# A change to a kernel

A Trainium2 kernel in Tile for eight cores. Each change is traced through the code before it is run; then its result is given, and at the end why.

## The inputs

From the reference program:

~~~python
kernel_name = 'mk_prb_d1_jaxref_r4_38bd3c'
_drawn_inputs = setup_float32
def setup_float32(seed: int=0):
    np.random.seed(seed)
    _w = jnp.asarray
    def _L0_attn_setup():
        import jax, jax.numpy as jnp
        import numpy as np
        K_FACTOR = 0.5
        key = jax.random.key(0)
        k1, k2, k3, k4 = jax.random.split(key, 4)
        B, S, H, I = (1, 512, 1024, 2752)
        x = jax.random.normal(k1, (B, S, H), dtype=jnp.float32)
        w_gate = jax.random.normal(k2, (I, H), dtype=jnp.float32) * 0.02
        w_up = jax.random.normal(k3, (I, H), dtype=jnp.float32) * 0.02
        w_down = jax.random.normal(k4, (H, I), dtype=jnp.float32) * 0.02
        return {'x': x, 'w_gate': w_gate, 'w_up': w_up, 'w_down': w_down}
    _L0_attn_in = _L0_attn_setup()
    def _L0_ffn_setup():
        import jax, jax.numpy as jnp
        import numpy as np
        HID, INT, LAT, NE, K = (1024, 2048, 512, 8, 2)
        LN_EPS = 1e-05
        def _layernorm(x, gamma, beta):
            mu = jnp.mean(x, axis=-1, keepdims=True)
            var = jnp.var(x, axis=-1, keepdims=True)
            return (x - mu) * jax.lax.rsqrt(var + LN_EPS) * gamma + beta
        key = jax.random.key(0)
        ks = jax.random.split(key, 8)
        s = lambda d: 1.0 / np.sqrt(d)
        return {'hidden_states': jax.random.normal(ks[0], (4, 512, HID), jnp.float32), 'gate_w': jax.random.normal(ks[1], (HID, NE), jnp.float32) * s(HID), 'up_w': jax.random.normal(ks[2], (HID, INT), jnp.float32) * s(HID), 'down_w': jax.random.normal(ks[3], (INT, HID), jnp.float32) * s(INT), 'fc1_w': jax.random.normal(ks[4], (HID, LAT), jnp.float32) * s(HID), 'fc2_w': jax.random.normal(ks[5], (LAT, HID), jnp.float32) * s(LAT), 'expert_w': jax.random.normal(ks[6], (LAT, LAT), jnp.float32), 'ln_gamma': jnp.ones((HID,), jnp.float32), 'ln_beta': jnp.zeros((HID,), jnp.float32)}
    _L0_ffn_in = _L0_ffn_setup()
    _d = {'L0_attn_x': _L0_attn_in['x'], 'L0_attn_w_gate': _L0_attn_in['w_gate'], 'L0_attn_w_up': _L0_attn_in['w_up'], 'L0_attn_w_down': _L0_attn_in['w_down'], 'L0_ffn_gate_w': _L0_ffn_in['gate_w'], 'L0_ffn_up_w': _L0_ffn_in['up_w'], 'L0_ffn_down_w': _L0_ffn_in['down_w'], 'L0_ffn_fc1_w': _L0_ffn_in['fc1_w'], 'L0_ffn_fc2_w': _L0_ffn_in['fc2_w'], 'L0_ffn_expert_w': _L0_ffn_in['expert_w'], 'L0_ffn_ln_gamma': _L0_ffn_in['ln_gamma'], 'L0_ffn_ln_beta': _L0_ffn_in['ln_beta']}
    _x0 = _d['L0_attn_x']
    _d['L0_attn_x'] = jax.random.normal(jax.random.fold_in(jax.random.key(0), 1), (4, 512, 1024), dtype=_x0.dtype)
    del _x0
    return _d
def setup_float32(seed=0):
    import zlib
    import numpy as np
    out = dict(_drawn_inputs(seed))
    spreads = {'L0_ffn_ln_gamma': (1.0, 0.2), 'L0_ffn_ln_beta': (0.0, 0.1)}
    factors = {}
    for name, (base, spread) in spreads.items():
        noise = np.random.default_rng([zlib.crc32(name.encode()), seed]).standard_normal(out[name].shape)
        drawn = base * np.exp(spread * noise) if base else spread * noise
        out[name] = jnp.asarray(drawn.astype(out[name].dtype))
    for name, factor in factors.items():
        out[name] = (out[name] * factor).astype(out[name].dtype)
    return out
def setup_inputs():
    return {k: jnp.asarray(v).astype(jnp.bfloat16) for k, v in setup_float32(0).items()}
~~~

## The kernel

This version passes the check below.

~~~python
from concourse import mybir
import concourse.bass as bass
from concourse.libnrt import PhysicalAddress, get_dma_mask_from_physical, logical_to_physical_core_id
AF = mybir.ActivationFunctionType
ALU = mybir.AluOpType
BF = mybir.dt.bfloat16
F32 = mybir.dt.float32
I16 = mybir.dt.int16
KB = 1024
I_DIM = 2752
NCH = 22
KEEP0 = 1376
FIRST, SECOND = 1, 0
PARTS = (
    (FIRST, 0, 512),
    (FIRST, 512, 512),
    (SECOND, 0, 256),
    (SECOND, 256, 256),
    (SECOND, 512, 256),
    (SECOND, 768, 128),
    (SECOND, 896, 64),
    (SECOND, 960, 64),
)
STORES = [(t, lo, 256) for t in (FIRST, SECOND) for lo in range(0, 1024, 256)]
NCHUNKS = [(0, 256), (256, 256), (512, 512), (1024, 512), (1536, 512), (2048, 512), (2560, 192)]
GP = [(0, 256), (256, 256), (512, 512), (1024, 512), (1536, 512), (2048, 512), (2560, 192)]
DP = [(0, 8), (8, 15), (15, 22)]
UP = [(2560, 192), (0, 256), (256, 512), (768, 512), (1280, 512), (1792, 512), (2304, 256)]
NWARM = 30
GROUPS = [list(range(8))]
def input_shard_spec():
    a8 = ("core_a", "core_b", "hbm")
    return {
        "L0_attn_x": (("core_a", "core_b"), "hbm", None),
        "L0_attn_w_gate": (None, a8),
        "L0_attn_w_up": (None, a8),
        "L0_attn_w_down": (a8, None),
        "L0_ffn_fc1_w": (a8, None),
    }
def kernel(tc, ins, outs):
    nc = tc.nc
    x_d = ins["L0_attn_x"][0, :, :].rearrange("(t p) h -> p t h", p=128)
    with tc.sbuf_pool(name="arena", bufs=1) as ar, tc.sbuf_pool(name="small", bufs=1) as sm, tc.psum_pool(
        name="mm", bufs=8
    ) as pm, tc.manual_schedule():
        gT = ar.tile([128, 8, I_DIM + 8], BF, name="gT", offset=0)
        dT = ar.tile([128, 8, NCH, 128], BF, name="dT", offset=0)
        uT = ar.tile([128, 8, I_DIM], BF, name="uT", offset=44 * KB)
        fin = ar.tile([128, 2, 8, 1024], BF, name="fin", offset=44 * KB)
        y = ar.tile([128, 2, 1024], F32, name="y", offset=76 * KB)
        upw = ar.tile([128, 8, 2048], BF, name="upw", offset=88 * KB)
        dnw = [ar.tile([128, 4, 1024], BF, name="dnw%d" % i, offset=(88 + 8 * i) * KB) for i in range(4)]
        fold = ar.tile([128, 8, 512], BF, name="fold", offset=56 * KB)
        fold_r = ar.tile([128, 512], BF, name="fold_r", offset=64 * KB)
        fc2 = ar.tile([128, 4, 1024], BF, name="fc2", offset=48 * KB)
        sfd = ar.tile([128, 2 * NCH + 7, 128], BF, name="sfd", offset=128 * KB)
        SO = (0, NCH + 1)
        sT = [sfd[:, o : o + NCH, :] for o in SO]
        f_T = sfd[:, 2 * NCH + 1 : 2 * NCH + 5, :]
        S0 = 128 * KB + 256 * (2 * NCH + 7)
        W5 = 5632
        AB = 2 * I_DIM
        s_s = ar.tile([128, NCH * 128 + 128], BF, name="s0", offset=S0)
        s_f = ar.tile([128, NCH * 128 + 768], BF, name="s1", offset=S0 + W5 + 256)
        s_t = [s_s, s_f]
        u_x = [s_s[:, 2816:2944], s_f[:, 3456:3584]]
        rl = ar.tile([128, 2, 512], BF, name="rl", offset=S0 + W5 + 256)
        S0 += 256 + 1536
        ab = [ar.tile([128, I_DIM], BF, name="ab%d" % t, offset=S0 + 2 * W5 + t * AB) for t in range(2)]
        pT = ar.tile([128, NCH, 256], BF, name="pT", offset=S0 + 2 * W5 + 2 * AB)
        junk = [ar.tile([128, I_DIM], BF, name="junk%d" % t, offset=S0 + 4 * W5 + (2 + t) * AB) for t in range(2)]
        gam = ar.tile([128, 1024], BF, name="gam", offset=124 * KB)
        bet = ar.tile([128, 1024], BF, name="bet", offset=126 * KB)
        g_T = ar.tile([128, I_DIM], BF, name="g_T", offset=S0 + 4 * W5 + 3 * AB)
        u_T = ar.tile([128, I_DIM], BF, name="u_T", offset=S0 + 4 * W5 + 4 * AB)
        d_T = ar.tile([128, NCH, 128], BF, name="d_T", offset=S0 + 4 * W5 + 4 * AB)
        R0 = S0 + 5 * W5 + 4 * AB
        xT = ar.tile([128, 8, 256], BF, name="xT", offset=R0)
        hT = ar.tile([128, 16, 256], BF, name="hT", offset=R0 + 4 * KB)
        exw = ar.tile([128, 4, 512], BF, name="exw", offset=116 * KB)
        eo = ar.tile([128, 4, 256], BF, name="eo", offset=84 * KB)
        x1 = ar.tile([128, 2, 1024], BF, name="x1", offset=120 * KB)
        xn = ar.tile([128, 2, 1024], BF, name="xn", offset=S0 + 2 * W5 + AB)
        idn = sm.tile([128, 128], BF, name="idn")
        ones = sm.tile([128, 128], BF, name="ones")
        G0 = S0 + 4 * W5 + 2 * AB
        diag = ar.tile([128, 128], BF, name="diag", offset=G0)
        thrB = [ar.tile([128, 128], BF, name="thrB%d" % t, offset=G0 + 256 * (t + 1)) for t in range(2)]
        mhalf = sm.tile([128, 1], F32, name="mhalf")
        st = sm.tile([128, 2, 2, 6], F32, name="st")
        mv = sm.tile([128, 2, 2], F32, name="mv")
        rstd = sm.tile([128, 2], F32, name="rstd")
        mean = sm.tile([128, 2, 2], F32, name="mean")
        rs = sm.tile([128, 2], F32, name="rs")
        rs2 = sm.tile([128, 2], F32, name="rs2")
        lg = sm.tile([128, 2, 8], F32, name="lg")
        t8 = sm.tile([128, 2, 8], F32, name="t8")
        rw = sm.tile([128, 2], F32, name="rw")
        cand = sm.tile([128, 1], F32, name="cand")
        cnt = sm.tile([128, 1], F32, name="cnt")
        okb = sm.tile([128, 1], F32, name="okb")
        nb = sm.tile([128, 1], F32, name="nb")
        asum = sm.tile([128, 1], F32, name="asum")
        q = sm.tile([128, 1], F32, name="q")
        scr = sm.tile([128, 16], BF, name="scr")
        thr = [sm.tile([128, 1], I16, name="thr%d" % t) for t in range(2)]
        def after(first, load):
            tc.add_manual_dep(
                load.ins,
                first.ins.name,
                mybir.DependencyInfo(mybir.DependencyClass.Sync, mybir.DependencyReason.DATA),
                reason="behind the exchange",
            )
        upw_d = ins["L0_ffn_up_w"][:, :].rearrange("(c p) f -> p c f", p=128)
        def upw_load(lo, n, c=0, cn=8):
            return nc.sync.dma_start(out=upw[:, c : c + cn, lo : lo + n], in_=upw_d[:, c : c + cn, lo : lo + n])
        for t in range(2):
            for h in range(2):
                nc.sync.dma_start(out=x1[:, t, 512 * h : 512 * h + 512], in_=x_d[:, t, 512 * h : 512 * h + 512])
        upw_load(0, 256)
        upw_load(256, 256)
        upw_load(512, 256)
        upw_load(768, 256)
        upw_load(1024, 256)
        nc.sync.dma_start_transpose(out=g_T[:, None, :], in_=ins["L0_attn_w_gate"][:, :])
        upw_load(1280, 256)
        def mm_tile():
            return pm.tile([128, 512], F32, name="mmp")
        def tr_tile():
            return pm.tile([128, 8, 128], BF, name="mmp")
        nc.gpsimd.memset(ones[:], 1.0)
        nc.gpsimd.memset(idn[:], 0.0)
        nc.gpsimd.affine_select(
            out=idn[:], in_=idn[:], pattern=[[-1, 128]], compare_op=ALU.not_equal, fill=1.0, base=0, channel_multiplier=1
        )
        nc.gpsimd.memset(mhalf[:], -0.5)
        nc.vector.memset(cand[:], 16384.0)
        nc.vector.memset(nb[:], 0.5 - 16384.0)
        def bn(src, t, c):
            nc.vector.bn_stats(out=st[:, t, c, :], in_=src[:, t, 512 * c : 512 * c + 512])
        def ln_scale(t, dst):
            r = dst[:, t : t + 1]
            nc.vector.bn_aggr(out=mv[:, t, :], in_=st[:, t, :, :])
            nc.gpsimd.tensor_scalar(out=r, in0=mv[:, t, 1:2], scalar1=1e-5, scalar2=None, op0=ALU.add)
            nc.gpsimd.tensor_tensor(out=r, in0=r, in1=mhalf[:], op=ALU.pow)
        def ln_norm(dst, src, t, lo=0, hi=1024, op1=ALU.mult):
            nc.vector.tensor_scalar(
                out=dst[:, t, lo:hi],
                in0=src[:, t, lo:hi],
                scalar1=mv[:, t, 0:1],
                scalar2=rstd[:, t : t + 1],
                op0=ALU.subtract,
                op1=op1,
            )
        warm = mm_tile()
        for i in range(NWARM):
            nc.tensor.matmul(warm[:, 0:128], lhsT=ones[:], rhs=ones[:], start=(i == 0), stop=(i == NWARM - 1))
        def x_sum(t, h):
            sl = slice(512 * h, 512 * h + 512)
            m = mean[:, t, h : h + 1]
            if t == 0:
                nc.vector.tensor_scalar(
                    out=xn[:, t, sl],
                    in0=x1[:, t, sl],
                    scalar1=1.0 / 1024,
                    scalar2=None,
                    op0=ALU.mult,
                    op1=ALU.add,
                    accum_out=m,
                )
            else:
                nc.scalar.activation(out=xn[:, t, sl], in_=x1[:, t, sl], func=AF.Copy, scale=1.0 / 1024, accum_out=m)
        def x_center(t, h):
            sl = slice(512 * h, 512 * h + 512)
            nc.vector.tensor_scalar(
                out=xn[:, t, sl],
                in0=x1[:, t, sl],
                scalar1=mean[:, t, 0:1],
                scalar2=mean[:, t, 1:2],
                op0=ALU.subtract,
                op1=ALU.subtract,
            )
        def x_transpose(t, h):
            tp = tr_tile()
            for c in range(4):
                k = 128 * (4 * h + c)
                nc.tensor.transpose(tp[:, c, :], xn[:, t, k : k + 128], idn[:])
            ev = nc.vector.tensor_copy if (t, h) == (1, 0) else nc.scalar.copy
            ev(out=xT[:, 4 * h : 4 * h + 4, 128 * t : 128 * t + 128], in_=tp[:, 0:4, :])
        for t in range(2):
            for h in range(2):
                x_sum(t, h)
        for t in range(2):
            for h in range(2):
                x_center(t, h)
        for t in range(2):
            for h in range(2):
                x_transpose(t, h)
        for t in range(2):
            bn(x1, t, 0)
            bn(x1, t, 1)
            ln_scale(t, rs)
        nc.gpsimd.tensor_tensor(out=rs2[:], in0=rs[:], in1=rs[:], op=ALU.mult)
        def gcast(cc, k, dst, src, o, n):
            inc = cc.remote_dma_broadcast_einops(
                dst[:, :, o : o + n], src[:, o : o + n], remote_sem=cc.sems[k], repeat="R p f -> S p R f"
            )
            cc.wait_inc(cc.sems[k], inc, acquire=[dst[:, :, o : o + n]])
        with tc.collective(replica_groups=GROUPS, shared_outs=[gT[:, :, 0:I_DIM]], sems=len(GP)) as cc:
            for i, (o, n) in enumerate(GP):
                gcast(cc, i, gT, g_T, o, n)
        g_in = nc.gpsimd.tensor_copy(out=scr[:, 0:11], in_=gT[:, 0, 0:I_DIM:256])
        def up_mm(ps, j, b, lo, n, cs=range(8), at=None):
            at = 256 * b if at is None else at
            i = 2 * j + b
            for c in cs:
                nc.tensor.matmul(
                    ps[:, at + lo : at + lo + n],
                    lhsT=upw[:, c, 128 * i : 128 * i + 128],
                    rhs=xT[:, c, lo : lo + n],
                    start=(c == 0),
                    stop=(c == 7),
                )
        def up_out(ps, j):
            a = nc.scalar.activation(out=rl[:, j % 2, :], in_=ps[:], func=AF.Relu)
            nc.vector.tensor_tensor(
                out=hT[:, 2 * j : 2 * j + 2, :].rearrange("p a b -> p (a b)"), in0=ps[:], in1=rl[:, j % 2, :], op=ALU.mult
            )
            return a
        lo_c, hi_c = range(4), range(4, 8)
        for j in range(8):
            if j == 0:
                early = [mm_tile() for b in range(2)]
                for lo in range(0, 256, 128):
                    for cs in (lo_c, hi_c):
                        for b in range(2):
                            up_mm(early[b], 0, b, lo, 128, cs, 0)
                for b, ps in enumerate(early):
                    r = rl[:, 0, 256 * b : 256 * b + 256]
                    nc.scalar.activation(out=r, in_=ps[:, 0:256], func=AF.Relu)
                    nc.vector.tensor_tensor(out=hT[:, b, :], in0=ps[:, 0:256], in1=r, op=ALU.mult)
                continue
            ps = mm_tile()
            for b in range(2):
                up_mm(ps, j, b, 0, 256)
            a = up_out(ps, j)
            if j == 2:
                after(a, upw_load(1536, 256))
                upw_load(1792, 256)
                nc.sync.dma_start(
                    out=gT[:, :, I_DIM : I_DIM + 8], in_=ins["L0_ffn_gate_w"][:, :].rearrange("(c p) f -> p c f", p=128)
                )
        def proj(t, w, o, n):
            ps = mm_tile()
            for c in range(8):
                nc.tensor.matmul(
                    ps[:, 0:n],
                    lhsT=xT[:, c, 128 * t : 128 * t + 128],
                    rhs=w[:, c, o : o + n],
                    start=(c == 0),
                    stop=(c == 7),
                )
            return ps
        def gate(t, k):
            o, n = NCHUNKS[k]
            ps = proj(t, gT, o, n if n > 192 else 200)
            if n == 192:
                nc.vector.tensor_copy(out=lg[:, t, :], in_=ps[:, 192:200])
            for lo, m, at in ((0, n, o),) if n > 192 else ((0, 192, o), (128, 64, o + 192)):
                a = nc.scalar.activation(out=s_t[t][:, at : at + m], in_=ps[:, lo : lo + m], func=AF.Silu, scale=rs[:, t : t + 1])
            nc.vector.tensor_scalar(
                out=ab[t][:, o : o + n].bitcast(I16),
                in0=s_t[t][:, o : o + n].bitcast(I16),
                scalar1=0x7FFF,
                scalar2=None,
                op0=ALU.bitwise_and,
            )
            return a
        def d_search(t):
            bit = 16384
            while bit >= 1:
                nc.vector.tensor_scalar(
                    out=junk[0][:].bitcast(I16),
                    in0=ab[t][:].bitcast(I16),
                    scalar1=cand[:],
                    scalar2=None,
                    op0=ALU.is_lt,
                    op1=ALU.add,
                    accum_out=cnt[:],
                )
                nc.vector.tensor_scalar(
                    out=okb[:], in0=cnt[:], scalar1=float(KEEP0), scalar2=float(bit), op0=ALU.is_le, op1=ALU.mult
                )
                last = bit == 1
                nc.vector.scalar_tensor_tensor(
                    out=thr[t][:] if last else cand[:],
                    in0=okb[:],
                    scalar=-1.0 if last else -bit / 2.0,
                    in1=cand[:],
                    op0=ALU.add,
                    op1=ALU.add,
                )
                bit //= 2
                yield
        def a_search(t):
            bit = 16384
            while bit >= 1:
                nc.scalar.activation(
                    out=junk[1][:], in_=ab[t][:].bitcast(I16), func=AF.Sign, bias=nb[:], scale=1.0, accum_out=asum[:]
                )
                nc.scalar.activation(out=q[:], in_=asum[:], func=AF.Sign, bias=1.0, scale=1.0)
                if bit > 1:
                    nc.scalar.activation(out=nb[:], in_=q[:], func=AF.Identity, bias=nb[:], scale=-bit / 2.0)
                bit //= 2
                yield
        ds, as_ = d_search(FIRST), a_search(SECOND)
        def dstep(n=1):
            for _ in range(n):
                next(ds, None)
        def astep(n=1):
            for _ in range(n):
                next(as_, None)
        for k in range(3):
            sent = gate(SECOND, k)
            gate(FIRST, k)
        for k in range(3, 7):
            gate(SECOND, k)
        astep()
        gate(FIRST, 3)
        astep()
        gate(FIRST, 4)
        gate(FIRST, 5)
        gate(FIRST, 6)
        def after_u(load):
            after(u_in, load)
        dnw_d = ins["L0_ffn_down_w"][:, :].rearrange("(c p) f -> p c f", p=128)
        def dnw_load(i):
            return nc.sync.dma_start(out=dnw[i][:], in_=dnw_d[:, 4 * i : 4 * i + 4, :])
        after(sent, dnw_load(0))
        after(g_in, nc.sync.dma_start_transpose(out=u_T[:, None, :], in_=ins["L0_attn_w_up"][:, :]))
        nc.sync.dma_start(out=exw[:], in_=ins["L0_ffn_expert_w"][:, :].rearrange("(c p) f -> p c f", p=128))
        nc.sync.dma_start(out=s_f[:, 2816:3328], in_=ins["L0_ffn_fc1_w"][:, :])
        for at in (3328, 3392):
            nc.sync.dma_start(out=s_f[:, at : at + 64], in_=ins["L0_attn_w_down"][:, 2688:2752])
        with tc.collective(replica_groups=GROUPS, shared_outs=[uT[:]], sems=len(UP)) as cc:
            for i, (o, n) in enumerate(UP):
                gcast(cc, i, uT, u_T, o, n)
        u_in = nc.gpsimd.tensor_copy(out=scr[:, 0:6], in_=uT[:, 0, 200:I_DIM:500])
        def u_rows(ps, i, at):
            for c in range(8):
                nc.tensor.matmul(
                    ps[:, at : at + 256],
                    lhsT=uT[:, c, 128 * i : 128 * i + 128],
                    rhs=xT[:, c, :],
                    start=(c == 0),
                    stop=(c == 7),
                )
        for jj in range(-1, 10):
            ps = mm_tile()
            if jj < 0:
                for t in range(2):
                    for c in range(8):
                        nc.tensor.matmul(
                            ps[:, 256 + 64 * t : 320 + 64 * t],
                            lhsT=xT[:, c, 128 * t : 128 * t + 128],
                            rhs=uT[:, c, 2688:2752],
                            start=(c == 0),
                            stop=(c == 7),
                        )
                u_rows(ps, 20, 0)
                for t in range(2):
                    for at in (0, 64):
                        nc.scalar.copy(out=u_x[t][:, at : at + 64], in_=ps[:, 256 + 64 * t : 320 + 64 * t])
                nc.scalar.copy(out=pT[:, 20, :], in_=ps[:, 0:256])
            else:
                u_rows(ps, 2 * jj, 0)
                u_rows(ps, 2 * jj + 1, 256)
                ev = nc.scalar.copy(out=pT[:, 2 * jj : 2 * jj + 2, :].rearrange("p a b -> p (a b)"), in_=ps[:])
                if jj == 2:
                    after(ev, dnw_load(1))
                    after_u(nc.sync.dma_start_transpose(out=sfd[:, NCH + 1 :, :], in_=s_f[:]))
                    after_u(nc.sync.dma_start_transpose(out=d_T[:, 0:21, :], in_=ins["L0_attn_w_down"][:, 0:2688]))
                    after_u(nc.sync.dma_start_transpose(out=sfd[:, 0 : NCH + 1, :], in_=s_s[:]))
                    nc.gpsimd.tensor_copy(out=d_T[:, 21, :], in_=sfd[:, 2 * NCH + 5, :])
                    for t, c in ((FIRST, 2 * NCH + 6), (SECOND, NCH)):
                        nc.gpsimd.tensor_copy(out=pT[:, 21, 128 * t : 128 * t + 128], in_=sfd[:, c, :])
                    for i in range(2, 4):
                        dnw_load(i)
            if jj % 2:
                astep()
        ps = mm_tile()
        for k in range(4):
            nc.tensor.matmul(ps[:], lhsT=f_T[:, k, :], rhs=exw[:, k, :], start=(k == 0), stop=(k == 3))
        fold_out = nc.scalar.copy(out=fold_r[:], in_=ps[:])
        with tc.collective(replica_groups=GROUPS, shared_outs=[dT[:], fold[:]], sems=len(DP) + 1) as cc:
            inc = cc.remote_dma_broadcast_einops(
                fold[:], fold_r[:], remote_sem=cc.sems[len(DP)], repeat="R p f -> S p R f"
            )
            cc.wait_inc(cc.sems[len(DP)], inc, acquire=[fold[:]])
            def latent(src, w, dst, kk, j):
                ps = mm_tile()
                for b in range(2):
                    m = 2 * j + b
                    for c in range(kk):
                        nc.tensor.matmul(
                            ps[:, 256 * b : 256 * b + 256],
                            lhsT=w[:, c, 128 * m : 128 * m + 128],
                            rhs=src[:, c, :],
                            start=(c == 0),
                            stop=(c == kk - 1),
                        )
                nc.vector.tensor_copy(out=dst[:, 2 * j : 2 * j + 2, :].rearrange("p a b -> p (a b)"), in_=ps[:])
            after(
                fold_out,
                nc.sync.dma_start(out=fc2[:], in_=ins["L0_ffn_fc2_w"][:, :].rearrange("(c p) f -> p c f", p=128)),
            )
            astep()
            dstep(15)
            def on_diag(t):
                nc.vector.tensor_tensor(
                    out=diag[:], in0=idn[:], in1=thr[t][:].bitcast(BF).to_broadcast([128, 128]), op=ALU.mult
                )
            on_diag(FIRST)
            for t in range(2):
                nc.vector.max(out=t8[:, t, :], in_=lg[:, t, :])
                nc.vector.tensor_scalar(
                    out=rw[:, t : t + 1],
                    in0=t8[:, t, 0:1],
                    scalar1=t8[:, t, 1:2],
                    scalar2=rs2[:, t : t + 1],
                    op0=ALU.add,
                    op1=ALU.mult,
                )
            def ffn_down(pss, t, c0, c1):
                for c in range(c0, c1):
                    for hh in range(2):
                        m = nc.tensor.matmul(
                            pss[hh][:],
                            lhsT=hT[:, c, 128 * t : 128 * t + 128],
                            rhs=dnw[c // 4][:, c % 4, 512 * hh : 512 * hh + 512],
                            start=(c == 0),
                            stop=(c == 15),
                        )
                return m
            def shared_out(pss, t):
                for hh in range(2):
                    o = y[:, t, 512 * hh : 512 * hh + 512]
                    r = rs2[:, t : t + 1]
                    if t == FIRST:
                        nc.scalar.activation(out=o, in_=pss[hh][:], func=AF.Identity, scale=r)
                    else:
                        nc.vector.tensor_scalar(out=o, in0=pss[hh][:], scalar1=r, scalar2=None, op0=ALU.mult)
            def routed(t):
                for hh in range(2):
                    ps = mm_tile()
                    for c in range(4):
                        nc.tensor.matmul(
                            ps[:],
                            lhsT=eo[:, c, 128 * t : 128 * t + 128],
                            rhs=fc2[:, c, 512 * hh : 512 * hh + 512],
                            start=(c == 0),
                            stop=(c == 3),
                        )
                    sl = slice(512 * hh, 512 * hh + 512)
                    nc.vector.scalar_tensor_tensor(
                        out=y[:, t, sl], in0=ps[:], scalar=rw[:, t : t + 1], in1=y[:, t, sl], op0=ALU.mult, op1=ALU.add
                    )
            def signed(t):
                nc.vector.tensor_tensor(
                    out=pT[:, :, 128 * t : 128 * t + 128],
                    in0=pT[:, :, 128 * t : 128 * t + 128],
                    in1=sT[t],
                    op=ALU.mult,
                )
                sb = sT[t].bitcast(I16)
                nc.vector.tensor_scalar(out=sb, in0=sb, scalar1=0x7FFF, scalar2=None, op0=ALU.bitwise_and)
            def spread(t):
                ps = mm_tile()
                nc.tensor.matmul(ps[:, 0:128], lhsT=ones[:], rhs=diag[:], start=True, stop=True)
                return ps
            def mask(t, ps):
                nc.vector.tensor_copy(out=thrB[t][:], in_=ps[:, 0:128])
                for lo, hi in ((0, 6), (6, 14), (14, 22)) if t == FIRST else ((14, 22), (0, 6), (6, 14)):
                    m = sT[t][:, lo:hi, :]
                    p = pT[:, lo:hi, 128 * t : 128 * t + 128]
                    nc.vector.tensor_tensor(
                        out=m, in0=m, in1=thrB[t][:, None, :].to_broadcast([128, hi - lo, 128]), op=ALU.is_ge
                    )
                    nc.vector.tensor_tensor(out=p, in0=p, in1=m, op=ALU.mult)
            def ln_in(t):
                bn(y, t, 0)
                bn(y, t, 1)
                ln_scale(t, rstd)
            def ln_out(t):
                nc.gpsimd.tensor_tensor(out=y[:, t, :], in0=y[:, t, :], in1=gam[:], op=ALU.mult)
                nc.gpsimd.tensor_tensor(out=y[:, t, :], in0=y[:, t, :], in1=x1[:, t, :], op=ALU.add)
            def ln_all(t):
                for a, b, op0, op1 in (
                    (mv[:, t, 0:1], gam[:], ALU.subtract, ALU.mult),
                    (rstd[:, t : t + 1], x1[:, t, :], ALU.mult, ALU.add),
                ):
                    nc.vector.scalar_tensor_tensor(
                        out=y[:, t, :], in0=y[:, t, :], scalar=a, in1=b, op0=op0, op1=op1
                    )
            signed(FIRST)
            def d_piece(i, first):
                lo, hi = DP[i]
                inc = cc.remote_dma_broadcast_einops(
                    dT[:, :, lo:hi, :].rearrange("p r c f -> p r (c f)"),
                    d_T[:, lo:hi, :].rearrange("p c f -> p (c f)"),
                    remote_sem=cc.sems[i],
                    repeat="R p f -> S p R f",
                )
                after(first, cc.last_trigger)
                cc.wait_inc(cc.sems[i], inc, acquire=[dT[:, :, lo:hi, :]])
            astep(3)
            sh = [[mm_tile() for hh in range(2)] for t in range(2)]
            m = ffn_down(sh[FIRST], FIRST, 0, 8)
            d_piece(0, fold_out)
            m = ffn_down(sh[SECOND], SECOND, 0, 8)
            after(m, nc.sync.dma_start(out=gam[:], in_=ins["L0_ffn_ln_gamma"][:].partition_broadcast(128)))
            after(m, nc.sync.dma_start(out=bet[:], in_=ins["L0_ffn_ln_beta"][:].partition_broadcast(128)))
            m = ffn_down(sh[FIRST], FIRST, 8, 16)
            for i in range(1, len(DP)):
                d_piece(i, m)
            for t in range(2):
                nc.gpsimd.tensor_tensor(out=x1[:, t, :], in0=bet[:], in1=x1[:, t, :], op=ALU.add)
            tps = spread(FIRST)
            signed(SECOND)
            mask(FIRST, tps)
            shared_out(sh[FIRST], FIRST)
            ffn_down(sh[SECOND], SECOND, 8, 12)
            latent(xT, fold, eo, 8, 0)
            latent(xT, fold, eo, 8, 1)
            ffn_down(sh[SECOND], SECOND, 12, 16)
            shared_out(sh[SECOND], SECOND)
            astep(15)
        routed(FIRST)
        ln_in(FIRST)
        routed(SECOND)
        ln_norm(y, y, FIRST)
        ln_out(FIRST)
        nc.vector.scalar_tensor_tensor(
            out=thr[SECOND][:], in0=q[:], scalar=0.5, in1=nb[:], op0=ALU.mult, op1=ALU.subtract
        )
        on_diag(SECOND)
        ln_in(SECOND)
        o_d = outs[0].rearrange("a b h -> (a b) h").rearrange("(r t p) h -> p t r h", t=2, p=128)
        def down(i, ps, c, rows=slice(0, 128), start=False, stop=False):
            t, lo, n = PARTS[i]
            nc.tensor.matmul(
                ps[:, 0:n],
                lhsT=pT[rows, c, 128 * t : 128 * t + 128],
                rhs=dT[rows, lo // 128 : -(-(lo + n) // 128), c, lo % 128 : lo % 128 + min(n, 128)],
                start=start,
                stop=stop,
            )
        sends = []
        def down_out(i, ps):
            t, lo, n = PARTS[i]
            for at in range(0, n, 256):
                m = min(n, 256)
                sl = slice(lo + at, lo + at + m)
                nc.vector.scalar_tensor_tensor(
                    out=fin[:, t, 0, sl],
                    in0=ps[:, at : at + m],
                    scalar=rs[:, t : t + 1],
                    in1=y[:, t, sl],
                    op0=ALU.mult,
                    op1=ALU.add,
                )
                sends.append((t, sl, next(k for k, p in enumerate(STORES) if p[0] == t and p[1] <= sl.start < p[1] + p[2])))
        with tc.collective(replica_groups=GROUPS, shared_outs=[fin[:, :, 1:8, :]], sems=len(STORES)) as cc:
            acc = [mm_tile() for i in range(2)]
            for c in range(14):
                for i in range(2):
                    if (c, i) == (6, 0):
                        tps = spread(SECOND)
                        mask(SECOND, tps)
                    down(i, acc[i], c, start=c == 0)
            acc += [mm_tile() for i in range(2, len(PARTS))]
            for i, ps in enumerate(acc):
                half = 64 * (i % 2)
                down(i, ps, 21, slice(half, half + 64), start=i > 1)
            for i in range(2):
                for c in range(14, 21):
                    down(i, acc[i], c, stop=c == 20)
            for i in range(2):
                down_out(i, acc[i])
            ln_all(SECOND)
            for i in range(2, len(PARTS)):
                for c in range(21):
                    down(i, acc[i], c, stop=c == 20)
                down_out(i, acc[i])
            for arm in tc.SwitchCoreId([mybir.EngineType.Pool, mybir.EngineType.SP], n=512):
                rank = arm.logical % 8
                first = arm.logical - rank
                phys = [logical_to_physical_core_id(first + r, arm.node_id_4, trn_type="TRN2") for r in range(8)]
                masks = [get_dma_mask_from_physical(p, phys[0]) for p in phys]
                if rank == 0:
                    cc.wait_entry_barrier(synchronizes=[fin[:, :, 1:8, :]])
                to = PhysicalAddress.from_phys(phys[0])
                for k, (t, lo, n) in enumerate(STORES):
                    if rank == 0:
                        sl = slice(lo, lo + n)
                        sent = sum(1 for p in sends if p[2] == k)
                        cc.wait_inc(
                            cc.sems[k], sent * sum(m.bit_count() for m in masks[1:]), acquire=[fin[:, t, 1:8, sl]]
                        )
                        nc.sync.dma_start(out=o_d[:, t, :, sl], in_=fin[:, t, :, sl])
                for t, sl, k in sends:
                    if rank != 0:
                        cc.remote_dma(
                            fin[:, t, rank, sl],
                            fin[:, t, 0, sl],
                            remote_sem=cc.sems[k],
                            pid=to.pnc,
                            routing_id=to.rid,
                            dma_engine_mask=masks[rank],
                        )
~~~

## The check

Each version is built for the chip and then run in the instruction-level simulator with its race detector on. The run must end, and the outputs must be finite and agree with the reference within bounds. A version can fail by a data race, a semaphore race, a deadlock, NaN or inf, wrong values, a read of memory that it has not written, or a refusal by the build. The simulator fills memory that was never written with NaN and refuses most reads of bytes that still belong to an earlier tile. Tile gives a tile its slot at its first write; tiles of one tag take their slots in the order in which the code first writes them, while other ready work may be reordered; a deadlock over slots is found when the kernel is built. The race detector takes semaphore waits and drains, with what follows from them, as order. Queue order serves between TensorE's matmuls and transposes, except in the row-tile case below; on another engine it does not order a compute instruction's write after an earlier compute instruction's read, whatever the distance. It also counts as data races, when nothing orders them, two engines on one PSUM bank and 32-partition quadrant, reads included; two matmuls from different row tiles of one tiling mode into one bank and quadrant; and two Pool instructions in which different Q7 cores both read or both write the same 16 partitions, the cores being counted from each operand's start partition. A wait on an engine's compute instruction covers its earlier compute instructions. Most reads of SBUF or PSUM bytes last written under another tensor's name are refused, padding included.

## Change 1, to the kernel above

~~~diff
--- before.py
+++ after.py
@@ -71,6 +71,7 @@
         junk = [ar.tile([128, I_DIM], BF, name="junk%d" % t, offset=S0 + 4 * W5 + (2 + t) * AB) for t in range(2)]
         gam = ar.tile([128, 1024], BF, name="gam", offset=124 * KB)
         bet = ar.tile([128, 1024], BF, name="bet", offset=126 * KB)
+        rows = ar.tile([128, 2, 1024], BF, name="rows", offset=84 * KB)
         g_T = ar.tile([128, I_DIM], BF, name="g_T", offset=S0 + 4 * W5 + 3 * AB)
         u_T = ar.tile([128, I_DIM], BF, name="u_T", offset=S0 + 4 * W5 + 4 * AB)
         d_T = ar.tile([128, NCH, 128], BF, name="d_T", offset=S0 + 4 * W5 + 4 * AB)
@@ -119,6 +120,8 @@
                 nc.sync.dma_start(out=x1[:, t, 512 * h : 512 * h + 512], in_=x_d[:, t, 512 * h : 512 * h + 512])
         upw_load(0, 256)
         upw_load(256, 256)
+        for i, n in enumerate(("L0_ffn_ln_gamma", "L0_ffn_ln_beta")):
+            nc.sync.dma_start(out=rows[0:1, i, :], in_=ins[n][None, :])
         upw_load(512, 256)
         upw_load(768, 256)
         upw_load(1024, 256)
@@ -201,6 +204,8 @@
             bn(x1, t, 1)
             ln_scale(t, rs)
         nc.gpsimd.tensor_tensor(out=rs2[:], in0=rs[:], in1=rs[:], op=ALU.mult)
+        nc.gpsimd.partition_broadcast(gam[:], rows[0:1, 0, :])
+        nc.gpsimd.partition_broadcast(bet[:], rows[0:1, 1, :])
         def gcast(cc, k, dst, src, o, n):
             inc = cc.remote_dma_broadcast_einops(
                 dst[:, :, o : o + n], src[:, o : o + n], remote_sem=cc.sems[k], repeat="R p f -> S p R f"
@@ -246,10 +251,8 @@
             a = up_out(ps, j)
             if j == 2:
                 after(a, upw_load(1536, 256))
-                upw_load(1792, 256)
-                nc.sync.dma_start(
-                    out=gT[:, :, I_DIM : I_DIM + 8], in_=ins["L0_ffn_gate_w"][:, :].rearrange("(c p) f -> p c f", p=128)
-                )
+            if j == 3:
+                after(a, upw_load(1792, 256))
         def proj(t, w, o, n):
             ps = mm_tile()
             for c in range(8):
@@ -323,6 +326,12 @@
         for k in range(3):
             sent = gate(SECOND, k)
             gate(FIRST, k)
+        after(
+            sent,
+            nc.sync.dma_start(
+                out=gT[:, :, I_DIM : I_DIM + 8], in_=ins["L0_ffn_gate_w"][:, :].rearrange("(c p) f -> p c f", p=128)
+            ),
+        )
         for k in range(3, 7):
             gate(SECOND, k)
         astep()
@@ -518,8 +527,6 @@
             m = ffn_down(sh[FIRST], FIRST, 0, 8)
             d_piece(0, fold_out)
             m = ffn_down(sh[SECOND], SECOND, 0, 8)
-            after(m, nc.sync.dma_start(out=gam[:], in_=ins["L0_ffn_ln_gamma"][:].partition_broadcast(128)))
-            after(m, nc.sync.dma_start(out=bet[:], in_=ins["L0_ffn_ln_beta"][:].partition_broadcast(128)))
             m = ffn_down(sh[FIRST], FIRST, 8, 16)
             for i in range(1, len(DP)):
                 d_piece(i, m)
@@ -538,12 +545,12 @@
         routed(FIRST)
         ln_in(FIRST)
         routed(SECOND)
-        ln_norm(y, y, FIRST)
-        ln_out(FIRST)
         nc.vector.scalar_tensor_tensor(
             out=thr[SECOND][:], in0=q[:], scalar=0.5, in1=nb[:], op0=ALU.mult, op1=ALU.subtract
         )
         on_diag(SECOND)
+        ln_norm(y, y, FIRST)
+        ln_out(FIRST)
         ln_in(SECOND)
         o_d = outs[0].rearrange("a b h -> (a b) h").rearrange("(r t p) h -> p t r h", t=2, p=128)
         def down(i, ps, c, rows=slice(0, 128), start=False, stop=False):
~~~

### Trace

1. The diff, hunk by hunk.
 - New SBUF name `rows`, [128, 2, 1024] BF at 84 KB.
 - Two SP DMAs load gamma and beta into `rows[0:1, i, :]`, after `upw_load(256, 256)`.
 - Two Pool `partition_broadcast` instructions fill `gam` and `bet`, just before the gate collective.
 - `upw_load(1792, 256)` moves from behind j = 2 to behind j = 3's Relu. The `gate_w` load leaves that loop.
 - The `gate_w` load into `gT[:, :, 2752:2760]` now follows the first gate loop, behind `sent`.
 - The late DMAs into `gam` and `bet`, each tied to `m`, go.
 - `thr[SECOND]` and `on_diag(SECOND)` move ahead of `ln_norm(y, y, FIRST)` and `ln_out(FIRST)`.
 No PSUM tag or `mm_tile()` call changes.

2. Bytes of `rows`. It spans 86016 to 90112 in each partition. `y` starts at 76 KB and takes 2·1024·4 = 8192 bytes, so it ends at 86016. `upw` starts at 90112. `gT` ends at 44160, `dT` at 45056, `fin` at 77824. `uT` runs from 45056 to 45056 + 8·2752·2 = 89088, which overlaps `rows`. `eo` covers 86016 to 88064, which overlaps too. The neighbours `y` and `upw` touch it exactly and share no byte.

3. Does anything read `rows` before it is written, or under another name? The broadcasts read `rows[0:1, 0, :]` and `rows[0:1, 1, :]`. The loop gives i = 0 gamma and i = 1 beta, each [1, 1024] from `ins[n][None, :]`, matching the destination. Partitions 1 to 127 of `rows` are neither written nor read. `uT` is read only after its own seven pieces: `UP` covers 2560–2752, 0–256, 256–768, 768–1280, 1280–1792, 1792–2304 and 2304–2560, all of 2752. `eo` is written by `latent` for j = 0 and 1, all four chunks, before `routed`. No read crosses names.

4. Can a remote core write `uT` while this core still reads `rows`? That region formerly had no earlier user, so this is a new ordering. The up collective names `shared_outs=[uT[:]]`, and the broadcasts come earlier in the code. The same declaration protects `dT` over `gT`'s matmul reads and `fin` over `uT`, `fold` and `fc2`: in each a remote write falls on bytes that another local name has just been reading. So readiness for a shared output follows earlier local accesses to its bytes. In addition, a Pool broadcast precedes the Pool reader `g_in`, and `u_T`'s load waits on `g_in`, though that orders only this core's sending. The declared shared output is what closes the receiving side. It adds no cross-core cycle, since the broadcast needs only two local DMAs.

5. Is the broadcast legal on Pool? The operands are SBUF, bf16, partition 0 to 128 partitions; PSUM is not touched. The Trainium skill's GPSIMD page assigns cross-partition movement to this engine. It does not describe this particular instruction or its argument list, so the builder's acceptance cannot be derived from the lines. Output operands start at partition 0, like the other Pool operands, so output partitions map to the same cores. `gam` and `bet` are different bytes.

6. Who else uses 124–128 KB before the broadcasts? `x1` ends at 126976, where `gam` starts; `bet` ends at 131072, where `sfd` starts. `exw` ends at 120 KB. The earlier write therefore overwrites nothing live, and nothing overwrites it before `ln_out`, `ln_all` and the `bet` add.

7. Pool readers of broadcast data. The GPSIMD page warns that consecutive Pool instructions are no barrier between cores. The consumers are `x1 = bet + x1` and `y * gam`, under the same names, so Tile records the read-after-write and emits its semaphore waits. `ln_all` reads `gam` on VectorE with an ordinary cross-engine wait. The order chain that left with the removed DMAs, `after(m, ...)`, guarded only those loads; the next `m` comes from `ffn_down(sh[FIRST], FIRST, 8, 16)` and still serves `d_piece`.

8. SP queue after the moves: `upw` 1280, `upw` 1536 after j = 2, `upw` 1792 after j = 3, `gate_w` after `sent`, `dnw[0]` after the same `sent`, then `u_T` after `g_in`. Could TensorE wait on something behind its own progress? For j = 3, i = 6 and 7 read columns 768 to 1023, loaded early. j = 5 reads 1280 to 1535. j = 6 reads 1536 to 1791, released by j = 2. j = 7 reads 1792 to 2047, released by j = 3. Each release precedes its use by four trips, so no cycle exists.

9. `gate_w` timing. `sent` after k = 2 is the Silu of `gate(SECOND, 2)`. Readers of columns 2752 to 2759 are only calls with n = 192, where `proj` takes 200 from 2560; that is k = 6 for both tiles. Both calls come after the load in code, so a wait on it is generated. TensorE reaches k = 2 before k = 6, and that Silu needs only k = 2's matmuls. Even a conservative wait on `gate(FIRST, 2)` would point backwards. The collective's own output is `gT[:, :, 0:I_DIM]`, excluding those eight columns, so no remote write meets this DMA. Later `dT` covers the bytes after the k = 6 matmuls.

10. The tail move on VectorE. Order becomes `routed(SECOND)`, `thr[SECOND]`, `on_diag(SECOND)`, `ln_norm`. `q` and `nb` are complete after `astep(15)`, which is earlier in code and on ScalarE. `a_search` touches neither `y` nor `rstd`, so ScalarE cannot be waiting for the moved `ln_norm`. `diag` was last read by `spread(FIRST)`, before `mask(FIRST, tps)`; its overwrite carries that wait. `junk[0]`, beneath `diag`, finished with `dstep(15)`. `spread(SECOND)` still follows `on_diag(SECOND)`. `ln_norm` still follows `ln_in(FIRST)`, and `ln_out` follows `ln_norm`. Values are unchanged.

11. Weighing. No address, wait or value fault emerges. The riskiest new access is the `rows` read beneath bytes that other cores later fill as `uT`, closed by `shared_outs=[uT[:]]` in the up collective. The remaining doubt is the builder's handling of the new Pool instruction, which no printed line settles. The forecast is that the version passes.

Verdict before the run: it passes the check (chance of passing: 80 in 100).

### Result

The version passed the check.

## Why change 1 passed

A near version read memory that it had not written, or went out of bounds:

~~~text
concourse.bass_interp.WorkerFailure: Worker process crashed during simulation: 2 (exit code 1), 4 (exit code 1), 6 (exit code 1), 7 (exit code 1)
Worker 2 raised RuntimeError: Attempt to read data for sbuf tensor gT_105 (id: 6) accessed memory that's partially uninitialized
(The other workers' errors are in this exception's `raised`, and on stderr.)
~~~

From that version to this one:

~~~diff
--- before.py
+++ after.py
@@ -327,4 +327,10 @@
             sent = gate(SECOND, k)
             gate(FIRST, k)
+        after(
+            sent,
+            nc.sync.dma_start(
+                out=gT[:, :, I_DIM : I_DIM + 8], in_=ins["L0_ffn_gate_w"][:, :].rearrange("(c p) f -> p c f", p=128)
+            ),
+        )
         for k in range(3, 7):
             gate(SECOND, k)
@@ -340,10 +346,4 @@
         def dnw_load(i):
             return nc.sync.dma_start(out=dnw[i][:], in_=dnw_d[:, 4 * i : 4 * i + 4, :])
-        after(
-            sent,
-            nc.sync.dma_start(
-                out=gT[:, :, I_DIM : I_DIM + 8], in_=ins["L0_ffn_gate_w"][:, :].rearrange("(c p) f -> p c f", p=128)
-            ),
-        )
         after(sent, dnw_load(0))
         after(g_in, nc.sync.dma_start_transpose(out=u_T[:, None, :], in_=ins["L0_attn_w_up"][:, :]))
~~~

The change holds because the moved `gate_w` load is written in the code ahead of its readers. Only the n = 192 calls, `gate(SECOND, 6)` and `gate(FIRST, 6)`, widen `proj` to 200 columns from 2560 and so read `gT[:, :, 2752:2760]`. In this version the `dma_start` into `gT[:, :, I_DIM : I_DIM + 8]` stands before `for k in range(3, 7)`, so Tile records a read-after-write and makes those matmuls wait.

The near version differs only in the place of that block: after all seven gate chunks, just before `after(sent, dnw_load(0))`. There the matmuls come first in the code, so no earlier write exists for them to wait on; `after(sent, ...)` only delays the load. The run stopped with "partially uninitialized" on `gT_105`. The message names no instruction, but the k = 6 matmuls are the only reads of `gT` that the near version's code places ahead of the write of their bytes.

The deciding rule is in the language's description and the code: dependencies follow the access history in traced order.

The other new risk, `rows` at 84 KB beneath `uT`, closes, as step 4 infers, through `shared_outs=[uT[:]]` and the broadcasts being traced before that collective. `gam` and `bet` are read under the names that the Pool broadcasts wrote.

On a chip. No chip run of this version is shown, and a pass in the simulator leaves that open.

The trace in hindsight. The forecast was right, and step 9 decided it: "Both calls come after the load in code, so a wait on it is generated" is exactly what the near version lacked. Step 11 instead ranked `rows` under `uT` as the riskiest access.

Step 8 is right at "Each release precedes its use by four trips": `upw` 1536 is released at j = 2 and first read at j = 6, four trips; 1792 is released at j = 3 and read at j = 7, also four, so that count stands. Its "j = 5 reads 1280 to 1535" stands too. 

Step 4 inferred from the other collectives how `shared_outs` behaves, and step 5 left the builder's acceptance of `partition_broadcast` open. The pass shows that the build accepts the instruction and that the simulator found no race on those bytes; it does not show by itself which mechanism orders them.

To carry over. When a load into a slice of a tile is moved, check that it still stands in the code before the first instruction that reads that slice, including a read widened by a special case such as 192 to 200 columns; an added dependency on the load delays it and does not make a reader wait.
